# A change to a kernel

A Trainium2 kernel in raw Bass. Each change is traced through the code before it is run; then its result is given, and at the end why.

## The inputs

From the reference program:

~~~python
kernel_name = 'mk_flamingo_gated_d1_seqx_r4_2fd0ee'
~~~

The reference program's inputs, by name, type and shape:

~~~text
x: float32 [4, 1024, 256]
ctx_768: float32 [4, 77, 192]
g_xattn: float32 [1]
g_ffn: float32 [1]
L0_xattn_Wq: float32 [256, 1024]
L0_xattn_Wk: float32 [192, 1024]
L0_xattn_Wv: float32 [192, 1024]
L0_xattn_Wo: float32 [1024, 256]
L0_xattn_bo: float32 [256]
L0_ffn_ln_w: float32 [256]
L0_ffn_ln_b: float32 [256]
L0_ffn_Wqkv: float32 [1536, 256]
L0_ffn_Wout_l: float32 [256, 512]
L0_ffn_rt_q: float32 [1, 256]
L0_ffn_rt_kv: float32 [1, 256]
L0_ffn_gamma: float32 [256]
L0_ffn_Wq: float32 [512, 256]
L0_ffn_Wkv: float32 [1024, 256]
L0_ffn_Wout_h: float32 [256, 512]
L0_ffn_null_kv: float32 [2, 8, 64]
L0_ffn_null_q: float32 [256]
~~~

## The kernel

This version passes the check below. Parts that the changes do not touch are left out, as marked.

~~~python
from contextlib import ExitStack
from math import log
import concourse.bass as bass
from concourse import mybir
F32 = mybir.dt.float32
F32R = mybir.dt.float32r
F16 = mybir.dt.float16
I32 = mybir.dt.int32
U32 = mybir.dt.uint32
ACT = mybir.ActivationFunctionType
ALU = mybir.AluOpType
AX_X = mybir.AxisListType.X
P = 128
B, N, C = 4, 1024, 256
CC = C // P
TB = N // P
NT = B * TB
EPS = 1e-5
XH, XD, M, XC = 16, 64, 77, 192
XI = XH * XD
XP = XH // 2
XKC = XC // 2
S1 = XH * M
KT = -(-S1 // P)
S1P = KT * P
# ... lines 26 to 33 stand in the diff
IN = H * DH
SCALE = DH ** -0.5
NQ, NKV = 128, 256
TINY = (1e-12 / C ** 0.5) ** 2
LIFT = 30
G = 3 * B
FETCH = 9.0 / 8.0
ROUTED = 2
CAP = 80.0
R = 2 * B
# ... lines 44 to 49 stand in the diff
    return ap.rearrange("p (h o) -> p h o", o=1).to_broadcast([ap.shape[0], ap.shape[1], m])
class Space:
    def __init__(self, nc, stack, phase):
        self.nc, self.stack, self.phase = nc, stack, phase
    def sb(self, name, shape, dt=F32):
        return self.stack.enter_context(self.nc.sbuf_tensor(f"{self.phase}_{name}", shape, dt))
    def sem(self, name):
        return self.stack.enter_context(self.nc.semaphore(f"{self.phase}_{name}"))
def cross_attention(nc, k, ps, d):
    XR, MV, RS, ident, tg, sraw = k["XR"], k["MV"], k["RS"], k["ident"], k["tg"], k["sraw"]
# ... lines 60 to 66 stand in the diff
        Wo = s.sb("Wo", [P, XP, C])
        Ghi, Glo = s.sb("Ghi", [P, CC, S1], F32R), s.sb("Glo", [P, CC, S1], F32R)
        Uhi, Ulo = s.sb("Uhi", [P, KT, C], F32R), s.sb("Ulo", [P, KT, C], F32R)
# ... lines 70 to 74 left out
        ctx = s.sb("ctx", [XKC, 2, B * M])
        RT = s.sb("RT", [P, 2, C])
        junk = s.sb("junk", [P, 2, 2, C])
        bo = s.sb("bo", [P, C])
# ... lines 79 to 92 stand in the diff
        scored, max_made, exp_made = s.sem("scored"), s.sem("max_made"), s.sem("exp_made")
        recip_made, probs_made = s.sem("recip_made"), s.sem("probs_made")
        p_turned, phi_made, plo_made = s.sem("p_turned"), s.sem("phi_made"), s.sem("plo_made")
# ... lines 96 to 105 stand in the diff
            return range(0, 3) if t == 0 else range(3, UN) if t == 1 else range(0)
        def g_fills(t):
            return range(GN // 2 * (t - TB), GN // 2 * (t - TB + 1)) if t >= TB else range(0)
        block = stack.enter_context(nc.Block())
# ... lines 110 to 126 stand in the diff
                for _ in range(2):
                    sp.dma_start(x1b[:, q], d["x"][0:P, :]).then_inc(x1_stored[q], 16)
                    sp.wait_ge(x1_stored[q], 16 * (_ + 1))
            x1v = d["x1_rows"].rearrange("(t p) c -> p t c", p=P)
            with sp.Fori(0, NT // 4) as i:
                for q in range(4):
                    sp.wait_ge(x1_made, 4 * i + q + 1)
                    sp.dma_start(x1v[:, bass.ds(4 * i + q, 1)], x1b[:, q:q + 1]).then_inc(x1_stored[q], 16)
                    sp.dma_start(XR[:, bass.ds(4 * i + q, 1)], x1b[:, q:q + 1]).then_inc(x1_stored[q], 16)
            for q in range(4):
                sp.wait_ge(x1_stored[q], 32 * (NT // 4 + 1))
            sp.wait_ge(wst_loaded, 16)
        @block.gpsimd
        def _(pool):
            pool.memset(ident[:], 0.0).then_inc(pool_once, 1)
# ... lines 142 to 163 stand in the diff
                             (d["g_ffn"].rearrange("(o n) -> o n", o=1).to_broadcast([P, 1]), tg[:, 1:2]),
                             (d["xbo"].rearrange("(o n) -> o n", o=1).to_broadcast([P, C]), bo[:]),
# ... lines 166 to 185 stand in the diff
                bank, hi, _ = u_group(n)
                act.wait_ge(u_mult, UN * b + n + 1)
                act.activation(hi, bank, ACT.Copy).then_inc(u_hi, 1)
# ... lines 189 to 203 stand in the diff
                    act.activation(VBD[rows, :, P - 1 + M * j:P - 1 + M * (j + 1)],
                                   vT[rows, :, b:b + 1, :].rearrange("p x o m -> p x (o m)") if last else
                                   vT[rows, :, bass.ds(b, 1), :].rearrange("p x o m -> p x (o m)"),
                                   ACT.Copy).then_inc(vbd_made, 1)
                for t in range(TB + 2):
                    if t >= 2:
                        for j in range(3):
                            w = min(512, S1P - 512 * j)
                            act.wait_ge(p_turned, 3 * (b * TB + t - 2) + j + 1)
                            act.activation(pThi[:, 512 * j:512 * j + w], banks_p[j][:, 0:w], ACT.Copy).then_inc(phi_made, 1)
                    if t < TB:
                        for j, (c0, c1) in enumerate(SCOLS):
                            if j == 1 and t < (TB - 1 if last else TB):
                                high_h(b * TB + t + 1, t + 1)
                            if j == 1 and t == 1:
                                for n in u_fills(t):
                                    high_u(b, n)
                            act.wait_ge(max_made, 3 * (b * TB + t) + j + 1)
                            for hd in range(c0 // M, c1 // M):
                                at = slice(M * hd, M * (hd + 1))
                                ins = act.activation(probs[:, t % 4, at], banks_s[j][:, M * hd - c0:M * (hd + 1) - c0], ACT.Exp,
                                                     bias=mx[:, t % 2, hd:hd + 1], accum_out=sm[:, t % 2, hd:hd + 1])
                            ins.then_inc(exp_made, 1)
                    if t == 0:
                        for n in u_fills(t):
                            high_u(b, n)
                    if not last:
                        for n in g_fills(t):
                            high_g(b, n)
            with act.Fori(0, B - 1) as b:
                batch_row(b, False)
# ... lines 235 to 261 stand in the diff
                dve.tensor_scalar(h[:, t % 2], flat(XR[:, i:i + 1] if type(i) is int else XR[:, bass.ds(i, 1)]),
                                  MV[:, i:i + 1, 0] if type(i) is int else MV[:, bass.ds(i, 1), 0],
                                  RS[:, i:i + 1] if type(i) is int else RS[:, bass.ds(i, 1)],
                                  ALU.subtract, ALU.mult).then_inc(h_made, 1)
# ... lines 266 to 278 stand in the diff
                                         ALU.subtract, ALU.mult, accum_out=sb8[:, j, u:u + 1]).then_inc(routed, 1)
            def batch_row(b, last):
# ... lines 281 to 290 stand in the diff
                            dve.tensor_reduce(mx[:, t % 2, c0 // M:c1 // M],
                                              banks_s[j][:, 0:c1 - c0].rearrange("p (h m) -> p h m", m=M),
                                              AX_X, ALU.max, negate=True).then_inc(max_made, 1)
                        if j == 0 and t >= 2:
                            for q in range(3):
                                w = min(512, S1P - 512 * q)
                                at = slice(512 * q, 512 * q + w)
                                dve.wait_ge(phi_made, 3 * (b * TB + t - 2) + q + 1)
                                dve.tensor_tensor(pTlo[:, at], banks_p[q][:, 0:w], pThi[:, at].bitcast(F32),
                                                  ALU.subtract).then_inc(plo_made, 1)
                    if t < (TB - 1 if last else TB):
                        low_h(b * TB + t + 1, t + 1)
                    if not last:
                        for n in g_fills(t):
                            low_g(b, n)
                    if t >= 2:
# ... lines 307 to 310 left out
                        dve.wait_ge(x1_stored[u % 4], 32 * (b * (TB // 4) + u // 4 + 1))
                        dve.scalar_tensor_tensor(x1b[:, u % 4], bank_o[:, 0:C], tg[:, 0:1],
                                                 flat(XR[:, bass.ds(i, 1)] if not last else XR[:, i:i + 1]),
# ... lines 314 to 322 stand in the diff
                        dve.bn_aggr(mvb[:, u], bst[:, u % 2]).then_inc(mv_made, 1)
                        if u >= 1:
                            route_product(u - 1, 1)
                    if t == 1:
                        low_u(b, t)
                    if t < TB:
                        dve.wait_ge(exp_made, 3 * (b * TB + t + 1))
# ... lines 330 to 336 stand in the diff
                dve.tensor_scalar(MV[:, rows], mvb[:], 0.0, None, ALU.add).then_inc(mv_kept, 1)
                dve.wait_ge(routed, 2 * TB * (b + 1))
                for j in range(2):
                    dve.tensor_scalar(sraw[:, j, rows], sb8[:, j], 0.0, None, ALU.add).then_inc(mv_kept, 1)
                dve.wait_ge(mv_kept, 3 * (b + 1))
            with dve.Fori(0, B - 1) as b:
                batch_row(b, False)
# ... lines 344 to 379 stand in the diff
                for t in range(TB + 2):
                    u = t - 2
                    i = b * TB + u
                    if u >= 0:
# ... lines 384 to 386 left out
                        for q in range(KT):
                            ins = pe.transpose(banks_p[q // 4][:, P * (q % 4):P * (q % 4 + 1)],
# ... lines 389 to 391 left out
                    if t < TB:
                        pe.wait_ge(hlo_made, b * TB + t + 1)
                        if t == 0:
                            pe.wait_ge(g_lo, GN * (b + 1))
                        passes = [(hh, g, c) for hh, g in ((hThi, Ghi), (hThi, Glo), (hTlo, Ghi)) for c in range(CC)]
                        for j, (c0, c1) in enumerate(SCOLS):
                            if t >= 1:
                                pe.wait_ge(exp_made, 3 * (b * TB + t - 1) + j + 1)
                            for n, (hh, g, c) in enumerate(passes):
                                ins = pe.matmul(banks_s[j][:, 0:c1 - c0], hh[:, t % 2, P * c:P * (c + 1)],
                                                g[:, c, c0:c1], start=(n == 0), stop=(n == len(passes) - 1))
                            ins.then_inc(scored, 1)
                    if t < (TB - 1 if last else TB):
                        turn(b * TB + t + 1, t + 1)
                    for n in u_fills(t):
# ... lines 407 to 410 left out
                        bank, _, _ = u_group(n)
                        for j in range(2):
                            q = 2 * n + j
                            over = [p for p in range(XP) if PW * p < P * (q + 1) and PW * (p + 1) > P * q]
                            for p in over:
                                at = P - 1 + P * q - PW * p
                                ins = pe.matmul(bank[:, C * j:C * (j + 1)], VBD[:, p, at:at + P], Wo[:, p],
# ... lines 418 to 427 stand in the diff
                        for q in range(KT):
                            if q % 4 == 0:
                                pe.wait_ge(plo_made, 3 * i + q // 4 + 1)
                            for n, (pt, uu) in enumerate(((pThi, Uhi), (pThi, Ulo), (pTlo, Uhi))):
                                ins = pe.matmul(bank_o[:, 0:C], pt[:, P * q:P * (q + 1)], uu[:, q],
                                                start=(q == 0 and n == 0), stop=(q == KT - 1 and n == 2))
                        ins.then_inc(pv_done, 1)
# ... lines 435 to 440 stand in the diff
    dve.tensor_tensor(tmp[:], tmp[:], a[:], ALU.mult).then_inc(sem, 1)
    dve.wait_ge(sem, n + 2)
    dve.tensor_scalar(tmp[:], tmp[:], -0.5, 1.5, ALU.mult, ALU.add).then_inc(sem, 1)
    dve.wait_ge(sem, n + 3)
    dve.tensor_tensor(out[:], r[:], tmp[:], ALU.mult).then_inc(sem, 1)
    dve.wait_ge(sem, n + 4)
def update_slot(b, t, n):
    return (b * TB + t) * 3 + n
def windowed_attention(nc, k, ps, d):
    XR, MV, ident, tg, sraw, IDX, X = k["XR"], k["MV"], k["ident"], k["tg"], k["sraw"], k["IDX"], k["X"]
    with ExitStack() as stack:
        s = Space(nc, stack, "window")
        Whi, Wlo = s.sb("Whi", [P, CC, 3 * IN], F32R), s.sb("Wlo", [P, CC, 3 * IN], F32R)
# ... lines 454 to 459 left out
        yT = s.sb("yT", [P, 2, CC, P])
# ... lines 461 to 463 left out
        RR, LA, LB, LC = (s.sb(n, [P, 2, NT]) for n in ("RR", "wLA", "wLB", "wLC"))
        RS, R2 = RR[:, 0], RR[:, 1]
        wb = s.sb("wb", [P, 2, CC])
# ... lines 467 to 469 left out
        bst = s.sb("wbst", [P, 2, 6])
# ... lines 471 to 475 left out
        rows = s.sb("rows", [P, 4])
        bits = s.sb("bits", [P, 16, 4], I32)
        smax, T, base, one, lnc, need, part, own_max, prefix = (s.sb(n, [P, 1]) for n in (
            "smax", "T", "base", "one", "lnc", "need", "part", "own_max", "prefix"))
        below = s.sb("below", [P, 3, SEG])
        part4, cand, kept = s.sb("part4", [P, 4]), s.sb("cand", [P, 4], I32), s.sb("kept", [P, 4])
# ... lines 482 to 485 left out
        k1, kk, lift, log_lift = (rows[:, n:n + 1] for n in range(4))
        inv_k, same, prior = blocks[:, 0], blocks[:, 1], blocks[:, 2]
        total = ps[7][:, C:C + 4]
        counts, found_ps, ranks_ps = ps[4][:, 0:4], ps[4][:, 16:16 + 2 * R], ps[5][:, 0:R * TB]
# ... lines 490 to 494 left out
        with ExitStack() as early:
            ysplit = Space(nc, early, "window").sb("ysplit", [P, 2, 2, CC, 4 * P], F32R)
# ... lines 497 to 501 left out
        banks_s, bank_e, banks_p, bank_v, bank_o = ps[0:2], ps[2], ps[3:6], ps[6], ps[7]
        loaded, w_loaded, once, split = s.sem("w_loaded2"), s.sem("w_loaded3"), s.sem("w_once"), s.sem("w_split")
        pool_once, z_stored, cleared = s.sem("w_pool"), s.sem("z_stored"), s.sem("w_cleared")
# ... lines 505 to 510 left out
        scored, max_made, max_joined, shifted, exp_made = (s.sem(n) for n in (
# ... lines 512 to 515 left out
        HB = TB // 2
        GROUPS = [(half, kind, m) for half in range(2) for kind in "qkv" for m in range(4)]
# ... lines 518 to 522 left out
        def evacs(n):
            return sum(2 if kind == "k" else 1 for _, kind, _ in GROUPS[:n + 1])
# ... lines 525 to 531 left out
        def _(sp):
            sp.dma_start(rows[:], d["rows128"]).then_inc(r_loaded, 16)
# ... lines 534 to 545 left out
            def store(i):
                for j in range(2):
                    sp.wait_ge(z_made, 2 * i + j + 1)
                    sp.dma_start(zv[:, bass.ds(2 * i + j, 1)], XR[:, bass.ds(2 * i + j, 1)]).then_inc(z_stored, 16)
                    sp.wait_ge(out_made, 2 * i + j + 1)
                    sp.dma_start(ov[:, bass.ds(2 * i + j, 1)], outb[:, j]).then_inc(out_stored[j], 16)
# ... lines 552 to 560 left out
            sp.wait_ge(z_stored, 16 * NT)
            for j in range(2):
                sp.wait_ge(out_stored[j], 16 * (NT // 2 + 1))
        @block.gpsimd
        def _(pool):
            pool.memset(SM[:], 0.0).then_inc(pool_once, 1)
            pool.memset(Z[:], 0.0).then_inc(pool_once, 1)
            pool.memset(one[:], 1.0).then_inc(pool_once, 1)
            pool.memset(part4[:], 0.0).then_inc(pool_once, 1)
            pool.iota(ranks[:], pattern=[[1, P]], base=1, channel_multiplier=0,
                      allow_small_or_imprecise_dtypes=True).then_inc(pool_once, 1)
            pool.iota(token[:], pattern=[[P, TB]], base=0, channel_multiplier=1,
                      allow_small_or_imprecise_dtypes=True).then_inc(pool_once, 1)
            pool.memset(KD[:], 0.0).then_inc(pool_once, 1)
            pool.wait_ge(split, 3)
            pool.tensor_tensor(flat(Wlo[:]), flat(Wst[:]), flat(Whi[:]).bitcast(F32), ALU.subtract).then_inc(wlo_made, 1)
            pool.memset(VX[:], 0.0).then_inc(pool_once, 1)
            pool.wait_ge(wlo_made, 1)
            pool.wait_ge(loaded, 16 * 4)
            pool.tensor_tensor(null[:], null[:], tg[:, 1:2].to_broadcast([P, C]), ALU.mult).then_inc(pool_once, 1)
            pool.wait_ge(pool_once, 9)
            def gather(g):
                if g == 0:
                    pool.wait_ge(idx_made, 1)
                pool.indirect_dma_start(X[:, g], None, d["x1_rows"],
                                        bass.IndirectOffsetOnAxis(ap=IDX[:, g:g + 1].bitcast(U32), axis=0)).then_inc(x_gathered, 16)
            def spread_values(b, half):
                for m in range(HB):
                    t = HB * half + m
                    n = NVX * b + max(2 * t - 1, 0)
                    pool.wait_ge(qkv_evac, NEV * b + evacs(GROUPS.index((half, "v", m))))
                    if t >= 1:
                        pool.wait_ge(vx_made, n)
                        pool.tensor_tensor(VX[0:W, t - 1], V[0:W, t], Z[0:W, 0:1].to_broadcast([W, IN]), ALU.add).then_inc(vx_made, 1)
                        n = n + 1
                    if t < TB - 1:
                        if t >= 1:
                            pool.wait_ge(vx_made, n)
                        pool.tensor_tensor(VX[W:P, t + 1], V[W:P, t], Z[W:P, 0:1].to_broadcast([W, IN]), ALU.add).then_inc(vx_made, 1)
            def clear(b, half):
                pool.wait_ge(vx_made, NVX * b + (2 * HB - 1 if half == 0 else NVX))
                pool.wait_ge(qkv_mult, NG * b + GH * (half + 1))
                zero = Z[:].rearrange("p (o n) -> p o n", o=1).to_broadcast([P, H, W])
                pool.tensor_tensor(probs[0:W, half, :, P:P + W], zero[0:W], zero[0:W], ALU.mult).then_inc(cleared, 1)
                pool.wait_ge(cleared, 4 * b + 2 * half + 1)
                pool.tensor_tensor(probs[W:P, half, :, P + W:2 * P], zero[W:P], zero[W:P], ALU.mult).then_inc(cleared, 1)
                pool.wait_ge(cleared, 4 * b + 2 * half + 2)
            def tiles(b, gathers):
                for t in range(TB + 3):
# ... lines 610 to 612 left out
                    if t < TB:
# ... lines 614 to 618 left out
                        pool.tensor_tensor(probs[:, t % 2, :, 0:P], E[:, t % 2, :, 0:P], cols(r, P), ALU.mult).then_inc(probs_made, 1)
                        pool.wait_ge(probs_made, 3 * i + 1)
                        pool.tensor_tensor(probs[0:W, t % 2, :, P + W:2 * P], E[0:W, t % 2, :, P:3 * W],
                                           cols(rc[0:W, t % 2], W), ALU.mult).then_inc(probs_made, 1)
                        pool.tensor_tensor(probs[W:P, t % 2, :, P:P + W], E[W:P, t % 2, :, P:3 * W],
                                           cols(rc[W:P, t % 2], W), ALU.mult).then_inc(probs_made, 1)
# ... lines 625 to 630 left out
                    if v >= 0:
# ... lines 632 to 634 left out
                        pool.tensor_tensor(outb[:, v % 2], flat(XR[:, bass.ds(i, 1)]), null[:], ALU.add).then_inc(out_made, 1)
# ... lines 636 to 640 left out
        def _(act):
            act.wait_ge(once, 3)
            act.activation(LB[:], LA[:], ACT.Ln).then_inc(split, 1)
            act.wait_ge(split, 1)
            act.activation(LC[:], LB[:], ACT.Exp, scale=-0.5).then_inc(split, 1)
            act.activation(flat(Whi[:]), flat(Wst[:]), ACT.Copy).then_inc(split, 1)
            act.wait_ge(turned, 1)
            act.activation(S[:], ps[2][:, 0:SEG], ACT.Copy).then_inc(split, 1)
            def log_sum():
                act.activation(lnc[:], total[:, 0:1], ACT.Ln, scale=lift).then_inc(ln_made, 1)
            def renew(n):
                act.wait_ge(renewed, 3 * n)
                act.activation(Wt[:], D[:], ACT.Exp).then_inc(r_exp, 1)
            def high(b, t):
                act.wait_ge(yT_made, 2 * (b * TB + t) + 2)
                act.activation(ysplit[:, t // HB, 0, :, P * (t % HB):P * (t % HB + 1)], yT[:, t % 2], ACT.Copy).then_inc(yhi_made, 1)
            act.wait_ge(once, 17)
            act.activation(Wt[:], D[:], ACT.Exp).then_inc(r_exp, 1)
# ... lines 659 to 663 left out
            act.wait_ge(pool_once, 7)
            def batch_row(b, stage, last=False):
                def out_of(n):
                    act.wait_ge(qkv_mult, NG * b + n + 1)
                    bank = group_bank(n)
                    half, kind, m = GROUPS[n]
                    at = slice(512 * half, 512 * half + 512)
                    if kind == "v":
                        act.activation(V[:, HB * half + m], bank[:], ACT.Copy).then_inc(qkv_evac, 1)
                    elif kind == "q":
                        act.activation(QT[:, m, at], bank[:], ACT.Copy, scale=SCALE).then_inc(qkv_evac, 1)
                    else:
                        for j in range(2):
                            rows = slice(DH * j, DH * (j + 1))
                            act.activation(KD[rows, m, j, at], bank[rows, :], ACT.Copy).then_inc(qkv_evac, 1)
# ... lines 679 to 682 left out
                for t in range(TB + 2):
# ... lines 684 to 687 left out
                    if u >= 0:
                        for g in range(4):
                            n = 4 * u + g
                            act.wait_ge(p_turned, 4 * TB * b + n + 1)
                            act.activation(pT[:, 2 * g:2 * g + 2].rearrange("p h k n -> p (h k n)"), banks_p[n % 3][:],
                                           ACT.Copy).then_inc(pT_made, 1)
# ... lines 694 to 724 left out
        def _(dve):
# ... lines 726 to 736 left out
            def low(b, t):
                dve.wait_ge(yhi_made, b * TB + t + 1)
                at = slice(P * (t % HB), P * (t % HB + 1))
# ... lines 740 to 750 left out
            for half in range(2):
                at = slice(SEG * half, SEG * (half + 1))
# ... lines 753 to 795 left out
            def keys():
# ... lines 797 to 855 left out
            def batch_row(b, stage, last=False):
# ... lines 857 to 959 left out
        def _(pe):
# ... lines 961 to 987 left out
            def batch_row(b, stage, last=False):
# ... lines 989 to 995 left out
                def project(n):
                    if n >= 4:
                        pe.wait_ge(qkv_evac, NEV * b + evacs(max(n - 4, GH - 1) if n >= GH else n - 4))
                    if stage == "name" and n == GH + 1:
                        pe.wait_ge(idx_made, 1)
                    passes = [(a, w, c) for a, w in ((0, Whi), (0, Wlo), (1, Whi)) for c in range(CC)]
                    half, kind, m = GROUPS[n]
                    for q, (a, w, c) in enumerate(passes):
                        if kind == "v":
                            lhs, rhs = ysplit[:, half, a, c, P * m:P * (m + 1)], w[:, c, 2 * IN:3 * IN]
                        else:
                            f = IN * (kind == "k") + P * m
                            lhs, rhs = w[:, c, f:f + P], ysplit[:, half, a, c]
                        ins = pe.matmul(group_bank(n)[:], lhs, rhs, start=(q == 0), stop=(q == len(passes) - 1))
                    ins.then_inc(qkv_mult, 1)
                    if stage == "name" and n == 2:
                        pe.wait_ge(picked, 3)
                        pe.matmul(counts[:, 0:1], same, part[:], start=True, stop=True)
                        pe.matmul(counts[:, 1:2], prior, J[:, SEG - 1:SEG], start=True, stop=True).then_inc(turned, 1)
                    if stage == "name" and n == 4:
                        pe.wait_ge(picked, 8)
                        pe.matmul(counts[:, 2:3], prior, J[:, SEG - 1:SEG], start=True, stop=True).then_inc(turned, 1)
                    if stage == "name" and n == 5:
                        pe.wait_ge(picked, 9)
                        for half in range(2):
                            ins = pe.matmul(ranks_ps[SEG * half:SEG * (half + 1)], D[:], ident[:, half::2], start=True, stop=True)
                        ins.then_inc(turned, 1)
                    if stage == "name" and n in NAMED:
                        for r in NAMED[n]:
                            pe.wait_ge(hot_made, r + 1)
                            for t in range(TB):
                                ins = pe.matmul(found_ps[:, 2 * r:2 * r + 2], hot[:, r % 2, t], tk[:, r, t], start=(t == 0), stop=(t == TB - 1))
                            ins.then_inc(found, 1)
# ... lines 1029 to 1035 left out
                for t in range(TB + 3):
# ... lines 1037 to 1054 left out
                    if 0 <= u < TB:
# ... lines 1056 to 1059 left out
                        for g in range(4):
# ... lines 1061 to 1063 left out
                            for q in range(4):
                                hh, kc = 2 * g + q // 2, q % 2
# ... lines 1066 to 1108 left out
def chosen_attention(nc, k, ps, d):
    ident, tg, IDX, X, mv, scl = k["ident"], k["tg"], k["IDX"], k["X"], k["xmv"], k["scl"]
    Wq, Wkv, Wo = k["hWq"], k["hWkv"], k["hWo"]
    with ExitStack() as stack:
# ... lines 1113 to 1124 left out
        def v_bank(n, j):
            return ps[2 + j] if type(n) is int and n == 0 else ps[5 + j]
# ... lines 1127 to 1130 left out
        pool_once = s.sem("pool_once")
# ... lines 1132 to 1134 left out
        scored, max_made, shifted, exp_made = s.sem("scored"), s.sem("max_made"), s.sem("shifted"), s.sem("exp_made")
# ... lines 1136 to 1140 left out
        def _(sp):
# ... lines 1142 to 1147 left out
        def _(pool):
            def rows_of(g):
                return bass.IndirectOffsetOnAxis(ap=IDX[:, g:g + 1].bitcast(U32), axis=0)
            def normalise(b):
                at = slice(3 * b, 3 * b + 3)
# ... lines 1153 to 1172 left out
        def _(act):
            act.wait_ge(pool_once, 3)
            def queries_keys(n):
                act.wait_ge(q_mult, n + 1)
                act.activation(QT[:].rearrange("p k n -> p (k n)"), ps[6][:], ACT.Copy, scale=SCALE).then_inc(q_made, 1)
                for m in range(HP):
                    if m % 2 == 0:
                        act.wait_ge(k_mult, 2 * n + m // 2 + 1)
                    for j in range(2):
                        rows = slice(DH * j, DH * (j + 1))
                        act.activation(KD[rows, m, j], ps[4 + m // 2][rows, NKV * (m % 2):NKV * (m % 2 + 1)],
                                       ACT.Copy).then_inc(kd_made, 1)
            def batch_row(b, last):
                for half in range(2):
                    if half == 0:
                        act.wait_ge(max_made, 5 * b + 5)
                    for h in range(4 * half, 4 * half + 4):
                        ins = act.activation(E[:, h], ps[h // 2][:, NKV * (h % 2):NKV * (h % 2 + 1)], ACT.Exp,
                                             bias=mx[:, h:h + 1], accum_out=sm[:, h:h + 1])
                    ins.then_inc(exp_made, 1)
                    if half == 0:
                        act.wait_ge(shifted, b + 1)
                        act.activation(e0[:], e0[:], ACT.Exp).then_inc(exp_made, 1)
                if not last:
                    queries_keys(b + 1)
                for g in range(4):
                    act.wait_ge(p_turned, 5 * b + 1 + g)
                    act.activation(pT[:, 2 * g:2 * g + 2].rearrange("p h k n -> p (h k n)"), p_bank(g)[:], ACT.Copy).then_inc(pT_made, 1)
                act.wait_ge(p_turned, 5 * b + 5)
                act.activation(p0T[:], p0_ps, ACT.Copy).then_inc(pT_made, 1)
# ... lines 1203 to 1207 left out
        def _(dve):
# ... lines 1209 to 1224 left out
            def batch_row(b, last):
                if not last:
                    scale_turned(b + 1)
                for p in range(HP):
                    dve.wait_ge(scored, 4 * b + p + 1)
                    dve.tensor_reduce(mx[:, 2 * p:2 * p + 2], ps[p][:].rearrange("p (h m) -> p h m", m=NKV), AX_X, ALU.max,
                                      negate=True).then_inc(max_made, 1)
                dve.wait_ge(max_made, 5 * b + 4)
                dve.scalar_tensor_tensor(mx[:], null_ps, -1.0, mx[:], ALU.mult, ALU.min).then_inc(max_made, 1)
                dve.wait_ge(max_made, 5 * b + 5)
                dve.tensor_tensor(e0[:], null_ps, mx[:], ALU.add).then_inc(shifted, 1)
                for half in range(2):
                    at = slice(4 * half, 4 * half + 4)
                    dve.wait_ge(exp_made, 3 * b + 2 + half)
                    dve.tensor_tensor(sm[:, at], sm[:, at], e0[:, at], ALU.add).then_inc(sum_made, 1)
                    dve.wait_ge(sum_made, 4 * b + 2 * half + 1)
                    dve.reciprocal(rc[:, at], sm[:, at]).then_inc(sum_made, 1)
                    dve.wait_ge(sum_made, 4 * b + 2 * half + 2)
                    for g in (2 * half, 2 * half + 1):
                        two = slice(2 * g, 2 * g + 2)
                        dve.tensor_tensor(E[:, two], E[:, two], cols(rc[:, two], NKV), ALU.mult).then_inc(probs_made, 1)
                dve.tensor_tensor(e0[:], e0[:], rc[:], ALU.mult).then_inc(probs_made, 1)
                dve.wait_ge(pv_done, b + 1)
                dve.tensor_copy(OT[:], bank_v[:]).then_inc(oT_made, 1)
                if not last:
                    values(b + 1)
                dve.wait_ge(projected, b + 1)
                dve.wait_ge(z_gathered, 16 * B)
                rows = slice(b, b + 1) if last else bass.ds(b, 1)
                dve.scalar_tensor_tensor(flat(out_rows[:, rows]), bank_o[:, 0:C], tg[:, 1:2],
                                         flat(Z[:, rows]), ALU.mult, ALU.add).then_inc(rows_made, 1)
# ... lines 1256 to 1261 left out
        def _(pe):
# ... lines 1263 to 1287 left out
            def batch_row(b, last):
# ... lines 1289 to 1301 left out
                for g in range(4):
# ... lines 1303 to 1312 left out
                    for q in range(4):
                        hh, kc = 2 * g + q // 2, q % 2
# ... lines 1315 to 1345 left out
def build_program(nc, d):
    with ExitStack() as stack:
        s = Space(nc, stack, "all")
        k = {"XR": s.sb("XR", [P, NT, C]), "ident": s.sb("ident", [P, P]), "MV": s.sb("MV", [P, NT, 2]),
             "RS": s.sb("RS", [P, NT]), "tg": s.sb("tg", [P, 2]), "sraw": s.sb("sraw", [P, 2, NT]),
             "IDX": s.sb("IDX", [P, 3 * B], I32)}
        ps = [stack.enter_context(nc.psum_tensor(f"ps{i}", [P, 512], F32)) for i in range(8)]
# ... lines 1353 to 1376 left out
    same = (np.arange(P)[:, None] // (P // R) == np.arange(P)[None, :] // (P // R)).astype(np.float64)
# ... lines 1378 to 1403 left out
~~~

## The check

Each version is built for the chip and then run in the instruction-level simulator with its race detector on. The run must end, and the outputs must be finite and agree with the reference within bounds. A version can fail by a data race, a semaphore race, a deadlock, NaN or inf, wrong values, a read of memory that it has not written, or a refusal by the build. The simulator fills memory that was never written with NaN and refuses most reads of bytes that still belong to an earlier tile.

## Change 1, to the kernel above

~~~diff
--- before.py
+++ after.py
@@ -26,8 +26,7 @@
 PW = 2 * M
 VW = P - 1 + PW + P - 1
 SCOLS = [(0, 6 * M), (6 * M, 12 * M), (12 * M, 16 * M)]
-GPAIRS = [(0, 3), (3, 6), (6, 8)]
-GN = CC * len(GPAIRS)
+GN = CC * 4
 UN = KT // 2
 H, DH, W = 8, 64, 64
 HP = H // 2
@@ -44,6 +43,7 @@
 SEG = N * R // P
 NEG = -1e9
 SMALLEST = 87.33655
+RSQRT_BITS = 1597463007.0
 def flat(ap):
     return ap.rearrange("p a b -> p (a b)")
 def cols(ap, m):
@@ -60,7 +60,7 @@
     with ExitStack() as stack:
         s = Space(nc, stack, "cross")
         Wkv = s.sb("Wkv", [XKC, 2, 2, XI])
-        KBD = s.sb("KBD", [P, B, XP, PW])
+        KH, KN = s.sb("KH", [P, XP, B, M]), s.sb("KN", [P, XP, M])
         vT = s.sb("vT", [P, XP, B, M])
         VBD = s.sb("VBD", [P, XP, VW])
         WqT = s.sb("WqT", [P, XP, C])
@@ -79,14 +79,17 @@
         bst = s.sb("bst", [P, 4, 6])
         x1b, mvb = s.sb("x1b", [P, 4, C]), s.sb("mvb", [P, TB, 2])
         sb8 = s.sb("sb8", [P, 2, TB])
-        LA, LB, LC = s.sb("LA", [P, NT]), s.sb("LB", [P, NT]), s.sb("LC", [P, NT])
+        LA, LB = s.sb("LA", [P, TB]), s.sb("LB", [P, TB])
+        mvn, bsn = s.sb("mvn", [P, TB, 2]), s.sb("bsn", [P, TB, 6])
         banks_s, banks_p, bank_h, bank_o = ps[0:3], ps[3:6], ps[6], ps[7]
-        kv_loaded, wq_loaded, wo_loaded, c_loaded = (s.sem(n) for n in (
-            "kv_loaded", "wq_loaded", "wo_loaded", "c_loaded"))
-        x_loaded = [s.sem(f"x_loaded_{q}") for q in range(B)]
+        k_loaded, v_loaded, wq_loaded, wo_loaded, c_loaded = (s.sem(n) for n in (
+            "k_loaded", "v_loaded", "wq_loaded", "wo_loaded", "c_loaded"))
+        x_first, x_rest = s.sem("x_first"), s.sem("x_rest")
         x1_stored = [s.sem(f"x1_stored_{q}") for q in range(4)]
-        pool_once, vec_once, act_once = s.sem("pool_once"), s.sem("vec_once"), s.sem("act_once")
+        pool_once, act_once = s.sem("pool_once"), s.sem("act_once")
         kv_mult, kv_evac, wst_loaded = s.sem("kv_mult"), s.sem("kv_evac"), s.sem("wst_loaded")
+        kn_made = s.sem("kn_made")
+        ahead_stats, ahead_mv, rstd_step = s.sem("ahead_stats"), s.sem("ahead_mv"), s.sem("rstd_step")
         g_mult, g_hi, g_lo = s.sem("g_mult"), s.sem("g_hi"), s.sem("g_lo")
         u_mult, u_hi, u_lo, vbd_made = s.sem("u_mult"), s.sem("u_hi"), s.sem("u_lo"), s.sem("vbd_made")
         h_made, h_turned, hhi_made, hlo_made = s.sem("h_made"), s.sem("h_turned"), s.sem("hhi_made"), s.sem("hlo_made")
@@ -96,10 +99,14 @@
         pv_done, bias_added, x1_made = s.sem("pv_done"), s.sem("bias_added"), s.sem("x1_made")
         stats_made, mv_made, routed = s.sem("stats_made"), s.sem("mv_made"), s.sem("routed")
         mv_kept, spaced = s.sem("mv_kept"), s.sem("spaced")
-        def g_group(n):
-            c, (p0, p1) = n // len(GPAIRS), GPAIRS[n % len(GPAIRS)]
-            at = slice(PW * p0, PW * p1)
-            return banks_s[n % 3][:, 0:PW * (p1 - p0)], Ghi[:, c, at], Glo[:, c, at]
+        def g_bank(b, n):
+            return ps[(0, 1, 2, 6, 3, 4, 5, 7)[n if type(b) is int else n % 4]]
+        def g_group(b, n):
+            c, half, j = n // 4, n // 2 % 2, n % 2
+            split = lambda ap: ap[:, c, 8 * M * half:8 * M * (half + 1)].rearrange("p (h j m) -> p j h m", j=2, m=M)[:, j]
+            return g_bank(b, n)[:, 0:4 * M].rearrange("p (h m) -> p h m", m=M), split(Ghi), split(Glo)
+        def v_bank(p):
+            return ps[(0, 1, 2, 6, 3, 4, 5, 7)[p]]
         def u_group(n):
             return banks_p[n % 3][:, 0:2 * C], flat(Uhi[:, 2 * n:2 * n + 2]), flat(Ulo[:, 2 * n:2 * n + 2])
         def u_fills(t):
@@ -110,17 +117,16 @@
         @block.sync
         def _(sp):
             xv = d["x"].rearrange("(t p) c -> p t c", p=P)
-            def load_x(q):
-                sp.dma_start(XR[:, q * TB:(q + 1) * TB], xv[:, q * TB:(q + 1) * TB]).then_inc(x_loaded[q], 16)
-            sp.dma_start(ctx[:], d["ctxT"].rearrange("(k p) n -> p k n", p=XKC)).then_inc(kv_loaded, 16)
-            sp.dma_start(Wkv[:, 0], d["xWk"].rearrange("(k p) n -> p k n", p=XKC)).then_inc(kv_loaded, 16)
-            sp.dma_start(Wkv[:, 1], d["xWv"].rearrange("(k p) n -> p k n", p=XKC)).then_inc(kv_loaded, 16)
-            load_x(0)
-            load_x(1)
+            def load_x(q, sem):
+                sp.dma_start(XR[:, q * TB:(q + 1) * TB], xv[:, q * TB:(q + 1) * TB]).then_inc(sem, 16)
+            sp.dma_start(ctx[:], d["ctxT"].rearrange("(k p) n -> p k n", p=XKC)).then_inc(k_loaded, 16)
+            sp.dma_start(Wkv[:, 0], d["xWk"].rearrange("(k p) n -> p k n", p=XKC)).then_inc(k_loaded, 16)
+            load_x(0, x_first)
             sp.dma_start(WqT[:], d["xWqT"].rearrange("(k p) n -> p k n", p=P)).then_inc(wq_loaded, 16)
-            load_x(2)
-            load_x(3)
+            sp.dma_start(Wkv[:, 1], d["xWv"].rearrange("(k p) n -> p k n", p=XKC)).then_inc(v_loaded, 16)
             sp.dma_start(Wo[:], d["xWo"].rearrange("(k p) n -> p k n", p=P)).then_inc(wo_loaded, 16)
+            for q in range(1, B):
+                load_x(q, x_rest)
             sp.wait_ge(kv_mult, 2 * XP)
             sp.dma_start(k["Wst"][:], d["WqkvT"].rearrange("(k p) n -> p k n", p=P)).then_inc(wst_loaded, 16)
             for q in range(4):
@@ -142,22 +148,27 @@
             pool.wait_ge(pool_once, 1)
             pool.affine_select(out=ident[:], in_=ident[:], compare_op=ALU.not_equal, fill=1.0, base=0,
                                pattern=[[-1, P]], channel_multiplier=1).then_inc(pool_once, 1)
-            pool.memset(KBD[:], 0.0).then_inc(pool_once, 1)
             pool.memset(VBD[:], 0.0).then_inc(pool_once, 1)
             pool.memset(probs[:, :, S1:S1P], 0.0).then_inc(pool_once, 1)
-            pool.wait_ge(pool_once, 5)
+            pool.wait_ge(pool_once, 4)
             pool.wait_ge(act_once, 1)
             pool.tensor_tensor(bo[:], bo[:], tg[:, 0:1].to_broadcast([P, C]), ALU.mult).then_inc(pool_once, 1)
-            pool.wait_ge(pool_once, 6)
-            with pool.Fori(0, B) as b:
+            pool.wait_ge(pool_once, 5)
+            def batch_row(b, last):
                 for t in range(TB):
                     i = b * TB + t
+                    if t == 2 and not last:
+                        pool.wait_ge(g_mult, GN * (b + 1))
+                        pool.tensor_copy(KN[:], KH[:, :, bass.ds(b + 1, 1), :].rearrange("p x o m -> p x (o m)")).then_inc(kn_made, 1)
                     pool.wait_ge(h_made, i + 1)
                     xt = flat(XR[:, bass.ds(i, 1)])
                     pool.tensor_tensor(xt, xt, bo[:], ALU.add).then_inc(bias_added, 1)
                     pool.wait_ge(recip_made, i + 1)
                     pr = probs[:, t % 4, 0:S1].rearrange("p (h m) -> p h m", m=M)
                     pool.tensor_tensor(pr, pr, cols(rc[:, t % 2], M), ALU.mult).then_inc(probs_made, 1)
+            with pool.Fori(0, B - 1) as b:
+                batch_row(b, False)
+            batch_row(B - 1, True)
         @block.scalar
         def _(act):
             for src, dst in ((d["g_xattn"].rearrange("(o n) -> o n", o=1).to_broadcast([P, 1]), tg[:, 0:1]),
@@ -166,20 +177,11 @@
                              (d["rt_q"].to_broadcast([P, C]), RT[:, 0]),
                              (d["rt_kv"].to_broadcast([P, C]), RT[:, 1])):
                 act.dma_start(dst, src).then_inc(c_loaded, 16)
-            act.wait_ge(pool_once, 3)
             for p in range(XP):
-                act.wait_ge(kv_mult, 2 * p + 1)
-                for j in range(2):
-                    rows = slice(XD * j, XD * (j + 1))
-                    act.activation(KBD[rows, :, p, M * j:M * (j + 1)],
-                                   ps[(2 * p) % 8][rows, 0:B * M].rearrange("p (b m) -> p b m", m=M),
-                                   ACT.Copy, scale=XD ** -0.5).then_inc(kv_evac, 1)
-                act.wait_ge(kv_mult, 2 * p + 2)
-                act.activation(flat(vT[:, p]), ps[(2 * p + 1) % 8][:, 0:B * M], ACT.Copy).then_inc(kv_evac, 1)
-            act.wait_ge(kv_evac, 3 * XP)
-            act.wait_ge(pool_once, 4)
+                act.wait_ge(kv_mult, p + 1)
+                act.activation(flat(KH[:, p]), ps[p][:, 0:B * M], ACT.Copy, scale=XD ** -0.5).then_inc(kv_evac, 1)
             def high_g(b, n):
-                bank, hi, _ = g_group(n)
+                bank, hi, _ = g_group(b, n)
                 act.wait_ge(g_mult, GN * (b + 1) + n + 1)
                 act.activation(hi, bank, ACT.Copy).then_inc(g_hi, 1)
             def high_u(b, n):
@@ -189,15 +191,16 @@
             def high_h(i, t):
                 act.wait_ge(h_turned, i + 1)
                 act.activation(hThi[:, t % 2], bank_h[:, 0:C], ACT.Copy).then_inc(hhi_made, 1)
+            for n in range(GN):
+                high_g(-1, n)
             act.wait_ge(c_loaded, 16 * 5)
             act.activation(tg[:], tg[:], ACT.Tanh).then_inc(act_once, 1)
-            act.wait_ge(vec_once, 1)
-            act.activation(LB[:], LA[:], ACT.Ln).then_inc(act_once, 1)
-            act.wait_ge(act_once, 2)
-            act.activation(LC[:], LB[:], ACT.Exp, scale=-0.5).then_inc(act_once, 1)
-            for n in range(GN):
-                high_g(-1, n)
+            for p in range(XP):
+                act.wait_ge(kv_mult, XP + p + 1)
+                act.activation(flat(vT[:, p]), v_bank(p)[:, 0:B * M], ACT.Copy).then_inc(kv_evac, 1)
             high_h(0, 0)
+            act.wait_ge(kv_evac, 2 * XP)
+            act.wait_ge(pool_once, 3)
             def batch_row(b, last):
                 for j in range(2):
                     rows = slice(XD * j, XD * (j + 1))
@@ -235,27 +238,27 @@
             batch_row(B - 1, True)
         @block.vector
         def _(dve):
-            def aggregate(i):
-                dve.wait_ge(stats_made, i + 1)
-                dve.bn_aggr(MV[:, i], bst[:, i % 4]).then_inc(mv_made, 1)
-            for i in range(NT):
-                if i % TB == 0:
-                    dve.wait_ge(x_loaded[i // TB], 16)
-                if i >= 4:
-                    dve.wait_ge(mv_made, i - 3)
-                dve.bn_stats(bst[:, i % 4], XR[:, i]).then_inc(stats_made, 1)
-                if i >= 1:
-                    aggregate(i - 1)
-            aggregate(NT - 1)
-            dve.wait_ge(mv_made, NT)
-            dve.tensor_scalar(LA[:], MV[:, :, 1], EPS, None, ALU.add).then_inc(vec_once, 1)
+            def measure(b, q):
+                x = XR[:, q] if type(b) is int else flat(XR[:, bass.ds((b + 1) * TB + q, 1)])
+                dve.bn_stats(bsn[:, q], x).then_inc(ahead_stats, 1)
+            def aggregate():
+                for q in range(TB):
+                    dve.bn_aggr(mvn[:, q], bsn[:, q]).then_inc(ahead_mv, 1)
+            def deviations(b):
+                at = slice(0, TB) if type(b) is int else bass.ds((b + 1) * TB, TB)
+                dve.wait_ge(ahead_mv, TB * (b + 2))
+                n = (RSQRT_STEPS + 2) * (b + 1)
+                dve.tensor_scalar(MV[:, at], mvn[:], 0.0, None, ALU.add).then_inc(rstd_step, 1)
+                dve.tensor_scalar(LA[:], mvn[:, :, 1], EPS, None, ALU.add).then_inc(rstd_step, 1)
+                dve.wait_ge(rstd_step, n + 2)
+                rsqrt_newton(dve, RS[:, at], LA[:], LB[:], rstd_step, n + 2)
             def low_u(b, t):
                 for n in u_fills(t):
                     bank, hi, lo = u_group(n)
                     dve.wait_ge(u_hi, UN * b + n + 1)
                     dve.tensor_tensor(lo, bank, hi.bitcast(F32), ALU.subtract).then_inc(u_lo, 1)
             def low_g(b, n):
-                bank, hi, lo = g_group(n)
+                bank, hi, lo = g_group(b, n)
                 dve.wait_ge(g_hi, GN * (b + 1) + n + 1)
                 dve.tensor_tensor(lo, bank, hi.bitcast(F32), ALU.subtract).then_inc(g_lo, 1)
             def normalise(i, t):
@@ -266,13 +269,16 @@
             def low_h(i, t):
                 dve.wait_ge(hhi_made, i + 1)
                 dve.tensor_tensor(hTlo[:, t % 2], bank_h[:, 0:C], hThi[:, t % 2].bitcast(F32), ALU.subtract).then_inc(hlo_made, 1)
-            dve.wait_ge(act_once, 3)
-            dve.wait_ge(vec_once, 1)
-            rsqrt_step(dve, RS, LC, LA, LB, vec_once, 1)
+            dve.wait_ge(x_first, 16)
+            for q in range(TB):
+                measure(-1, q)
+            dve.wait_ge(ahead_stats, TB)
+            aggregate()
+            for n in range(GN):
+                low_g(-1, n)
+            deviations(-1)
             normalise(0, 0)
             normalise(1, 1)
-            for n in range(GN):
-                low_g(-1, n)
             low_h(0, 0)
             def route_product(u, j):
                 dve.scalar_tensor_tensor(junk[:, u % 2, j], x1b[:, u % 4], mvb[:, u, 0:1], RT[:, j],
@@ -281,10 +287,21 @@
                 for t in range(TB + 2):
                     if 1 <= t < (TB - 1 if last else TB):
                         dve.wait_ge(h_turned, b * TB + t)
+                        if t == TB // 2 + 1 and not last:
+                            dve.wait_ge(ahead_stats, TB * (b + 2))
                         normalise(b * TB + t + 1, t + 1)
+                        if t == TB // 2 + 1 and not last:
+                            aggregate()
                     if t == TB + 1 and not last:
                         dve.wait_ge(h_turned, b * TB + TB)
                         normalise(b * TB + TB + 1, TB + 1)
+                    if 1 <= t <= TB // 2 and not last:
+                        if t == 1:
+                            dve.wait_ge(x_rest, 16 * (B - 1))
+                        measure(b, 2 * t - 2)
+                        measure(b, 2 * t - 1)
+                    if t == TB // 2 + 1 and not last:
+                        deviations(b)
                     for j, (c0, c1) in enumerate(SCOLS):
                         if t < TB:
                             dve.wait_ge(scored, 3 * (b * TB + t) + j + 1)
@@ -314,9 +331,9 @@
                                                  ALU.mult, ALU.add).then_inc(x1_made, 1)
                         dve.wait_ge(x1_made, i + 1)
                         dve.bn_stats(bst[:, u % 2], x1b[:, u % 4]).then_inc(stats_made, 1)
-                        dve.wait_ge(stats_made, i + NT + 1)
+                        dve.wait_ge(stats_made, i + 1)
                         if u >= 1:
-                            dve.wait_ge(mv_made, i + NT)
+                            dve.wait_ge(mv_made, i)
                             route_product(u - 1, 0)
                         else:
                             dve.tensor_scalar(junk[:, 0, 0, 0:1], tg[:, 0:1], 0.0, None, ALU.mult).then_inc(spaced, 1)
@@ -330,7 +347,7 @@
                         dve.reciprocal(rc[:, t % 2], sm[:, t % 2]).then_inc(recip_made, 1)
                     if t == 0:
                         low_u(b, t)
-                dve.wait_ge(mv_made, NT + TB * (b + 1))
+                dve.wait_ge(mv_made, TB * (b + 1))
                 for j in range(2):
                     route_product(TB - 1, j)
                 rows = slice(b * TB, (b + 1) * TB) if last else bass.ds(b * TB, TB)
@@ -344,36 +361,37 @@
             batch_row(B - 1, True)
         @block.tensor
         def _(pe):
-            pe.wait_ge(kv_loaded, 16 * 3)
+            def project(v, p, bank):
+                for kc in range(2):
+                    ins = pe.matmul(bank[:, 0:B * M], Wkv[:, v, kc, P * p:P * (p + 1)], ctx[:, kc], start=(kc == 0), stop=(kc == 1))
+                ins.then_inc(kv_mult, 1)
+            pe.wait_ge(k_loaded, 16 * 2)
             for p in range(XP):
-                for v in range(2):
-                    n = 2 * p + v
-                    if n >= 8:
-                        pe.wait_ge(kv_evac, 3 * (n // 2 - 4) + (2 if v == 0 else 3))
-                    for kc in range(2):
-                        ins = pe.matmul(ps[n % 8][:, 0:B * M], Wkv[:, v, kc, P * p:P * (p + 1)], ctx[:, kc],
-                                        start=(kc == 0), stop=(kc == 1))
-                    ins.then_inc(kv_mult, 1)
-            pe.wait_ge(kv_evac, 3 * XP)
-            pe.wait_ge(pool_once, 5)
-            pe.wait_ge(wq_loaded, 16)
-            def make_g(b, n):
-                bank, _, _ = g_group(n)
-                if n >= 3:
-                    pe.wait_ge(g_lo, GN * (b + 1) + n - 2)
-                c, (p0, p1) = n // len(GPAIRS), GPAIRS[n % len(GPAIRS)]
-                for p in range(p0, p1):
-                    keys = KBD[:, b + 1, p] if type(b) is int else KBD[:, bass.ds(b + 1, 1), p, :].rearrange("p o m -> p (o m)")
-                    ins = pe.matmul(bank[:, PW * (p - p0):PW * (p - p0 + 1)], WqT[:, p, P * c:P * (c + 1)], keys,
-                                    start=True, stop=True)
-                ins.then_inc(g_mult, 1)
+                project(0, p, ps[p])
+            def make_g(b, c):
+                for p in range(XP):
+                    for j in range(2):
+                        rows, bank = slice(XD * j, XD * (j + 1)), g_bank(b, 4 * c + 2 * (p // 4) + j)
+                        keys = KH[rows, p, 0] if type(b) is int else KN[rows, p]
+                        ins = pe.matmul(bank[:, M * (p % 4):M * (p % 4 + 1)], WqT[rows, p, P * c:P * (c + 1)], keys,
+                                        start=True, stop=True)
+                        if p % 4 == 3:
+                            ins.then_inc(g_mult, 1)
             def turn(i, t):
                 pe.wait_ge(h_made, i + 1)
                 for c in range(CC):
                     ins = pe.transpose(bank_h[:, P * c:P * (c + 1)], h[:, t % 2, P * c:P * (c + 1)], ident[:])
                 ins.then_inc(h_turned, 1)
-            for n in range(GN):
-                make_g(-1, n)
+            pe.wait_ge(wq_loaded, 16)
+            pe.wait_ge(kv_evac, XP)
+            for c in range(CC):
+                make_g(-1, c)
+            pe.wait_ge(v_loaded, 16)
+            for p in range(XP):
+                pe.wait_ge(g_lo, p + 1)
+                project(1, p, v_bank(p))
+            pe.wait_ge(pool_once, 4)
+            pe.wait_ge(kv_evac, 2 * XP)
             turn(0, 0)
             pe.wait_ge(wo_loaded, 16)
             def batch_row(b, last):
@@ -418,10 +436,14 @@
                                                 start=(p == over[0]), stop=(p == over[-1]))
                         ins.then_inc(u_mult, 1)
                     if not last:
-                        for n in g_fills(t):
-                            if n == 0:
-                                pe.wait_ge(exp_made, 3 * TB * (b + 1))
-                            make_g(b, n)
+                        if t == TB:
+                            pe.wait_ge(exp_made, 3 * TB * (b + 1))
+                            pe.wait_ge(hlo_made, TB * (b + 1) + 1)
+                            pe.wait_ge(kn_made, b + 1)
+                            make_g(b, 0)
+                        if t == TB + 1:
+                            pe.wait_ge(g_lo, GN * (b + 1) + 4)
+                            make_g(b, 1)
                     if u >= 0:
                         if u >= 1:
                             pe.wait_ge(x1_made, i)
@@ -435,6 +457,17 @@
             with pe.Fori(0, B - 1) as b:
                 batch_row(b, False)
             batch_row(B - 1, True)
+RSQRT_STEPS = 10
+def rsqrt_newton(dve, out, a, tmp, sem, n):
+    dve.tensor_scalar(out.bitcast(I32), a.bitcast(I32), -0.5, RSQRT_BITS, ALU.mult, ALU.add).then_inc(sem, 1)
+    for m in range(3):
+        dve.wait_ge(sem, n + 3 * m + 1)
+        dve.tensor_tensor(tmp, out, out, ALU.mult).then_inc(sem, 1)
+        dve.wait_ge(sem, n + 3 * m + 2)
+        dve.scalar_tensor_tensor(tmp, tmp, -0.5, a, ALU.mult, ALU.mult).then_inc(sem, 1)
+        dve.wait_ge(sem, n + 3 * m + 3)
+        dve.scalar_tensor_tensor(out, tmp, 1.5, out, ALU.add, ALU.mult).then_inc(sem, 1)
+    dve.wait_ge(sem, n + RSQRT_STEPS)
 def rsqrt_step(dve, out, r, a, tmp, sem, n):
     dve.tensor_tensor(tmp[:], r[:], r[:], ALU.mult).then_inc(sem, 1)
     dve.wait_ge(sem, n + 1)
~~~

### Trace

1. The diff in order.
 - Constants: `GN` goes from 6 to `CC * 4` = 8; `RSQRT_BITS` is new.
 - SBUF: `KBD` becomes `KH` and `KN`; `LA`/`LB` shrink, `LC` goes, `mvn` and `bsn` come.
 - Semaphores: split load semaphores, `x_first`, `x_rest`, `kn_made`, `ahead_stats`, `ahead_mv`, `rstd_step`; `vec_once` goes.
 - `g_bank`, `g_group`, `v_bank` reassign PSUM banks.
 - SP: load order. Pool: no `KBD` memset, a `KN` copy at t == 2, batch loop split.
 - ACT: K and V evacuations separate, Ln/Exp removed, waits moved.
 - DVE: statistics of the next batch inside the batch, Newton rsqrt, `mv_made`/`stats_made` bases lose `NT`.
 - PE: K projection, G by 64-row halves, V projection, new waits around `make_g`.

2. Space and semaphores. `KBD` took 4·8·154·4 = 19712 bytes per partition; `KH` takes 9856 and `KN` 2464. The new statistics tiles are 64 and 192 bytes. Use falls. Semaphores: six go, eight come.

3. Startup banks. K projections fill `ps[0]` to `ps[7]` with no reuse, `kv_mult` 1..8. ACT waits `p + 1`, writes all of `KH[:, p]`, `kv_evac` 1..8. PE waits `kv_evac, XP` before G overwrites those banks. Closed.

4. Does the G increment order match the waits? n = 4c + 2(p // 4) + j. For c=0 the increments come at p=3 j=0, p=3 j=1, p=7 j=0, p=7 j=1, which are n = 0,1,2,3; c=1 gives 4..7. `high_g(-1, n)` waits n+1 and reads a bank with four 77-column blocks, all written. Head 2p+j belongs at (2p+j)·M; `split` gives 8M·half + (2h+j)·M, the same offset. Shapes are [128, 4, 77] on both sides.

5. Can the two row tiles collide? PSUM rules in the Trainium skill make two unordered TensorE writes from different row tiles of one tiling mode into one bank × quadrant a collision. No bank ever takes both halves. Operands `WqT[rows, ...]` and `KH[rows, ...]` start at the same partition, 0 or 64, legal row tiles. Each block is one matmul with start and stop, so clearing the bits of the bank loses nothing.

6. V projection. `v_bank(p)` is the bank of G group n=p; PE waits `g_lo, p + 1`, which follows the ACT and DVE reads of that bank. ACT waits `XP + p + 1` and evacuates; `kv_evac` ends at 16. PE waits 16 before `turn(0, 0)` writes bank 6. SP still waits `kv_mult` 16 before `Wst`. ACT reaches `high_h(0, 0)` after all V evacuations, so no cycle arises.

7. Pool counts. Increments are ident 1, select 2, `VBD` 3, `probs` 4, `bo` 5. ACT waits 3 before writing `VBD`, PE waits 4 before using ident and `VBD`. The waits before the bo product are 4 and `act_once` 1.

8. DVE lost its wait on `act_once`. Who orders `tg` before its use at u=0 and `RT` before its use at u=1? Pool passes `act_once` before its first `probs` product, and ACT passed `c_loaded` 80 before that increment. The bias-add wait in lines 307–310 is left out, but another chain serves: the value product on PE needs transposed probabilities, ACT's `phi_made` follows `p_turned`, and DVE waits `phi_made` before the x1 work. The producer waits of the transposes are in left-out, untouched lines. No missing edge shows in the printed lines.

9. Loop G, b=0. At t=8 PE waits `exp_made` 24 (banks 0–2 finished), `hlo_made` 9, and `kn_made` 1. `hlo_made` 9 follows `low_h(8)`, issued at t=7, so bank 6 is free. `make_g(b, 0)` writes banks 0,1,2,6. DVE handles n=0..3 at t=8, before its x1 work. At t=9 PE waits `g_lo` 8+4=12 and reuses the banks. Next batch t=0 waits `g_lo` 16 before scoring and before the next turn into bank 6. `g_fills` gives 0..3 at t=8 and 4..7 at t=9. ACT's `g_mult` waits are 9..16; PE makes them before the value product of the same trip, so neither side blocks the other.

10. `KN`. At b=0, t=2, Pool waits `g_mult` 8, which lies behind all `KH` evacuations; it copies block 1. At b=1 it waits 16, after both `make_g(0, ·)` reads of `KN`. At b=2 it waits 24 and copies block 3. Both names are in SBUF, legal for Pool.

11. Next-batch statistics. `measure(-1, 0..7)` gives `ahead_stats` 8, waited before `aggregate`. In batch 0, t=1..4 measures q=0..7 after `x_rest` 48 (three loads). At t=5 the wait is 16, then eight aggregates, then `ahead_mv` 16. `bsn` is rewritten only after the previous deviations waited `ahead_mv`; `mvn` only after its readers were waited through `rstd_step`. Could Pool have changed the XR rows first? Its bias add of row 8 waits `h_made` 9, issued at t=7, after the measured statistics were waited. The first row of batch 1 is normalised at t=7, after t=5 wrote `MV` and `RS` and waited.

12. `rstd_step`. Two writes, then 1 + 3·3 = 10, total 12 per call; n = 12(b+1). Inside, waits fall at n+1, n+2, n+3 and again three later, each after the producing write. Does the guess compute correctly? The vector engine converts int32 to fp32, so -0.5·bits + 1597463007 is the usual first estimate up to some tens of units; output goes back to int32. Each pass forms y(1.5 - 0.5·a·y²): error about 3e-2, then 2e-3, 5e-6, then rounding. The bounds are not threatened.

13. Rebased counts. At row i the x1 `bn_stats` reaches `stats_made` i+1; `mv_made` i before the first route product of u-1; the batch end waits 8(b+1). Early statistics no longer increment these semaphores, so the bases agree. Final `MV` rows b and ahead rows b+1 do not overlap.

14. Weighing: no access was left unordered and no wait lacks its increments. The riskiest new access is the reuse of bank 6 by the loop's G groups, closed by `pe.wait_ge(hlo_made, TB * (b + 1) + 1)` before and the next batch's `g_lo` GN·(b+1) after. The residue is in builder handling of the dynamic bitcast and left-out lines. The forecast is a pass.

Verdict before the run: it passes the check (chance of passing: 84 in 100).

### Result

The version passed the check. It also gave the right result on a Trainium2 chip.

## Why change 1 passed

A near version failed with a data race:

~~~text
PsumBankConflict: PSUM bank conflict (core 0): PE WRITE(ps2) and the earlier PE WRITE(ps2) both use PSUM bank 2, partitions 0-31, and nothing orders them: the earlier instruction is PE instruction #20 and engine PE is only synchronized with PE instructions through #16. PSUM collision: two Tensor Engine matmuls from different row tiles (stationary operands at SBUF partitions 64 and 0, tiling mode 64x128) write the same PSUM bank quadrant (partitions 0-127 and 0-127) without ordering. The PE array runs different row tiles of one tiling mode concurrently; on trn2 this is NRT error 1004 (PSUM_COLLISION) at 4 or more fp32 columns per matmul and silently wrong sums at 1-2 columns.
[cut]
~~~

From that version to this one (the hunks that bear on the fault; 6 others are left out):

~~~diff
--- before.py
+++ after.py
@@ -27,5 +27,5 @@
 VW = P - 1 + PW + P - 1
 SCOLS = [(0, 6 * M), (6 * M, 12 * M), (12 * M, 16 * M)]
-GN = CC * 3
+GN = CC * 4
 UN = KT // 2
 H, DH, W = 8, 64, 64
@@ -99,16 +100,12 @@
         stats_made, mv_made, routed = s.sem("stats_made"), s.sem("mv_made"), s.sem("routed")
         mv_kept, spaced = s.sem("mv_kept"), s.sem("spaced")
-        def g_banks(b, c):
-            return banks_p if type(b) is int and c == 1 else banks_s
+        def g_bank(b, n):
+            return ps[(0, 1, 2, 6, 3, 4, 5, 7)[n if type(b) is int else n % 4]]
         def g_group(b, n):
-            c, part = n // 3, n % 3
-            if part == 1:
-                tail = slice(12 * M, 16 * M)
-                return g_banks(b, c)[2][:, 0:4 * M], Ghi[:, c, tail], Glo[:, c, tail]
-            j = part // 2
-            split = lambda ap: ap[:, c, 0:12 * M].rearrange("p (h j m) -> p j h m", j=2, m=M)[:, j]
-            return g_banks(b, c)[j][:, 0:6 * M].rearrange("p (h m) -> p h m", m=M), split(Ghi), split(Glo)
+            c, half, j = n // 4, n // 2 % 2, n % 2
+            split = lambda ap: ap[:, c, 8 * M * half:8 * M * (half + 1)].rearrange("p (h j m) -> p j h m", j=2, m=M)[:, j]
+            return g_bank(b, n)[:, 0:4 * M].rearrange("p (h m) -> p h m", m=M), split(Ghi), split(Glo)
         def v_bank(p):
-            return ps[(7, 6, 0, 2, 1, 3, 5, 4)[p]]
+            return ps[(0, 1, 2, 6, 3, 4, 5, 7)[p]]
         def u_group(n):
             return banks_p[n % 3][:, 0:2 * C], flat(Uhi[:, 2 * n:2 * n + 2]), flat(Ulo[:, 2 * n:2 * n + 2])
@@ -370,16 +370,12 @@
                 project(0, p, ps[p])
             def make_g(b, c):
-                banks = g_banks(b, c)
-                def head(p, j):
-                    rows = slice(XD * j, XD * (j + 1))
-                    keys = KH[rows, p, 0] if type(b) is int else KN[rows, p]
-                    out = banks[j][:, M * p:M * (p + 1)] if p < 6 else banks[2][:, M * (2 * (p - 6) + j):M * (2 * (p - 6) + j + 1)]
-                    return pe.matmul(out, WqT[rows, p, P * c:P * (c + 1)], keys, start=True, stop=True)
                 for p in range(XP):
-                    even = head(p, 0)
-                    if p >= 5 and p != 6:
-                        even.then_inc(g_mult, 1)
-                    odd = head((p + 6) % XP, 1)
-                odd.then_inc(g_mult, 1)
+                    for j in range(2):
+                        rows, bank = slice(XD * j, XD * (j + 1)), g_bank(b, 4 * c + 2 * (p // 4) + j)
+                        keys = KH[rows, p, 0] if type(b) is int else KN[rows, p]
+                        ins = pe.matmul(bank[:, M * (p % 4):M * (p % 4 + 1)], WqT[rows, p, P * c:P * (c + 1)], keys,
+                                        start=True, stop=True)
+                        if p % 4 == 3:
+                            ins.then_inc(g_mult, 1)
             def turn(i, t):
                 pe.wait_ge(h_made, i + 1)
~~~

The easiest place to break is the half-height product in `make_g`. `rows = slice(XD * j, XD * (j + 1))` starts the stationary operand at partition 0 or 64, so heads with j = 0 and j = 1 are different row tiles. They are issued alternately with no wait between them. The Trainium skill's PSUM page and the message give the same rule: different row tiles of one tiling mode must not write one bank quadrant unordered.

Here `g_bank(b, 4 * c + 2 * (p // 4) + j)` keeps them apart. For c = 0, j = 0 gets banks 0 and 2 and j = 1 gets 1 and 6. At startup c = 1 gives 3 and 5 against 4 and 7; in the loop `n % 4` reuses the first split, after the `g_lo` wait.

The near version sent p = 6 and 7 of both halves to `banks[2]`. Its order was `head(p, 0)`, then `head((p + 6) % XP, 1)`, so j = 1 wrote that bank early and j = 0 late, unordered. The message names ps2, operands at partitions 64 and 0, and PE #20. With sixteen K matmuls counted first, #20 is likely `head(7, 1)` and the later write `head(6, 0)`. Four groups per c (`GN = CC * 4`) remove the shared bank. The simulator and the chip run both passed.

The trace in hindsight. Step 5 decided it: recounted, j = 0 takes banks 0, 2, 3, 5 and j = 1 takes 1, 6, 4, 7, which is the very property that the near version lacked. Step 14 ranked the loop's reuse of bank 6 as riskiest; its closing waits are sound, but the near run points to step 5 instead. Step 8 rested partly on left-out lines for the order of `tg` and `RT`, and step 12 on an int32 output conversion that it took for granted. The pass on the simulator and the right result on the chip settle both for this kernel, as well as the residue about the dynamic bitcast.

To carry over. When a matmul is split into contraction halves starting at partitions 0 and 64, list the PSUM bank quadrants each half writes and check that no bank quadrant takes both halves without an ordering wait or an explicit drain, tail groups included.
